# A change to a kernel

A Trainium2 kernel in Tile for eight cores. Each change is traced through the code before it is run; then its result is given, and at the end why.

## The inputs

From the reference program:

~~~python
kernel_name = 'mk_conv_attn_hybrid_d2_conv_nchw256_r2_8e67aa'
~~~

The reference program's inputs, by name, type and shape, before any split over the cores:

~~~text
x: bfloat16 [2, 128, 32, 32]
L0_conv_gn_weight: bfloat16 [128]
L0_conv_gn_bias: bfloat16 [128]
L0_conv_qkv_weight: bfloat16 [384, 128]
L0_conv_out_weight: bfloat16 [128, 128]
L0_conv_out_bias: bfloat16 [128]
L1_attn_Wk: bfloat16 [128, 128]
L1_attn_bk: bfloat16 [128]
L1_attn_Wq: bfloat16 [128, 128]
L1_attn_bq: bfloat16 [128]
L1_attn_Wv: bfloat16 [128, 128]
L1_attn_bv: bfloat16 [128]
L1_attn_Wr: bfloat16 [128, 128]
L1_attn_br: bfloat16 [128]
L1_ffn_Wr: bfloat16 [128, 8]
L1_ffn_br: bfloat16 [8]
L1_ffn_ln_g: bfloat16 [8, 128]
L1_ffn_ln_b: bfloat16 [8, 128]
L1_ffn_W1: bfloat16 [8, 128, 512]
L1_ffn_b1: bfloat16 [8, 512]
L1_ffn_W2: bfloat16 [8, 512, 128]
L1_ffn_b2: bfloat16 [8, 128]
~~~

## The kernel

This version passes the check below.

~~~python
import math
import ml_dtypes
import numpy as np
import concourse.bass as bass
from concourse import mybir
AF = mybir.ActivationFunctionType
ALU = mybir.AluOpType
AX = mybir.AxisListType
BF = mybir.dt.bfloat16
F32 = mybir.dt.float32
I32 = mybir.dt.int32
RG = [list(range(8))]
EPS = 1e-5
SAFE = 1e30
HALF_BITS = int(np.float32(0.5).view(np.int32))
def input_shard_spec():
    return {}
def kernel(tc, ins, outs):
    nc = tc.nc
    out = outs[0]
    PE, ACT, DVE, POOL, SP = (mybir.EngineType.PE, mybir.EngineType.Activation, mybir.EngineType.DVE,
                              mybir.EngineType.Pool, mybir.EngineType.SP)
    eye = np.eye(128, dtype=np.float32)
    hmask = np.kron(np.eye(8), np.ones((16, 16))).astype(np.float32)
    one0 = np.zeros((128, 128), np.float32)
    one0[0, :] = 1.0
    cb = np.concatenate([eye, np.ones((128, 128), np.float32), one0, hmask], axis=1)
    cbf_d = nc.inline_tensor(cb.astype(ml_dtypes.bfloat16), name="cbf")
    gmask = np.kron(np.eye(16), np.full((8, 8), 1.0 / 8192)).astype(np.float32)
    hm4 = np.kron(np.eye(4), np.ones((32, 1))).astype(np.float32)
    cfm = np.concatenate([gmask, hm4, hm4 / math.sqrt(128.0), np.full((128, 2), -0.5, np.float32), np.full((128, 1), EPS, np.float32),
                          np.full((128, 5), 1.0, np.float32)], axis=1)
    cf_d = nc.inline_tensor(cfm, name="cf32")
    with (
        tc.sbuf_pool(name="const", bufs=1) as cp,
        tc.sbuf_pool(name="work", bufs=2) as wp,
        tc.psum_pool(name="psT", bufs=4) as psT,
        tc.psum_pool(name="psM", bufs=4) as psM,
        tc.manual_schedule(engines={PE, ACT, DVE, POOL}),
    ):
        def mm_tile(shape, dt=F32):
            return psM.tile(shape, dt, name="mm", tag="mm")
        def bank(shape):
            return psT.tile(shape, F32, name="t", tag="t")
        def nosync(a, b):
            tc.add_manual_dep(a.ins, b.ins.name,
                              mybir.DependencyInfo(mybir.DependencyClass.NoSync, mybir.DependencyReason.DATA),
                              reason="engine order")
        x_sb = [cp.tile([128, 1024], BF, name=f"x{b}") for b in range(2)]
        xv = ins["x"][:].rearrange("b c h w -> b c (h w)")
        cbf = cp.tile([128, 512], BF, name="cbf_sb")
        qkvw = cp.tile([32, 4, 3, 128], BF, name="qkvw")
        rows = cp.tile([32, 128], BF, name="rows")
        rows2 = cp.tile([32, 128], BF, name="rows2")
        row0 = cp.tile([128, 2, 128], BF, name="row0")
        cf = cp.tile([128, 144], F32, name="cf_sb")
        wsm = cp.tile([128, 5, 128], BF, name="wsm")
        w1_sb = cp.tile([128, 8, 512], BF, name="w1_sb")
        w2_sb = cp.tile([128, 8, 512], BF, name="w2_sb")
        xo = cp.tile([128, 2, 128], BF, name="xo")
        b1_sb = cp.tile([128, 512], BF, name="b1_sb")
        wr_sb = cp.tile([128, 8], BF, name="wr_sb")
        fbr = cp.tile([128, 8], BF, name="fbr")
        b2_sb = cp.tile([8, 128], BF, name="b2_sb")
        ez = [cp.tile([128, 4, 2, 48], BF, name=f"ez{b}") for b in range(2)]
        va = [cp.tile([128, 8, 17], BF, name=f"va{b}") for b in range(2)]
        identf = cp.tile([128, 128], F32, name="identf")
        wrf = cp.tile([128, 8], F32, name="wrf")
        V = [cp.tile([128, 8, 4, 33], BF, name=f"v{b}") for b in range(2)]
        ident, onesb, one0b = cbf[:, 0:128], cbf[:, 128:256], cbf[:, 256:384]
        hmask3 = cbf[:, 384:512].rearrange("p (h v) -> p h v", h=8)
        gmaskf, mhalf, epst = cf[:, 0:128], cf[:, 136:138], cf[:, 138:139]
        onesf = cf[:, 139:140]
        nc.sync.dma_start(out=x_sb[0][:], in_=xv[0])
        nc.scalar.dma_start(out=cbf[:, 0:128], in_=cbf_d[:, 0:128])
        nc.scalar.dma_start(out=qkvw[:], in_=ins["L0_conv_qkv_weight"][:].rearrange("(n t d) c -> d n t c", n=4, t=3))
        nc.scalar.preload_act_table_set("natural_log_exp_and_others")
        zz = cp.tile([128, 640], BF, name="zz")
        nc.vector.memset(zz[:], 0.0)
        def spin(n):
            w = bank([128, 512])
            for _ in range(n):
                nc.tensor.matmul(w[:], lhsT=zz[:, 0:128], rhs=zz[:, 128:640], start=True, stop=True)
        nc.vector.memset(rows[:], 0.0)
        nc.vector.memset(rows2[:], 0.0)
        nc.vector.memset(row0[:], 0.0)
        nc.vector.memset(b1_sb[:], 0.0)
        nc.sync.dma_start(out=cf[:], in_=cf_d[:])
        for i, n in enumerate(["L0_conv_gn_weight", "L0_conv_gn_bias"]):
            nc.sync.dma_start(out=rows[i : i + 1, :], in_=ins[n][:].unsqueeze(0))
        nc.sync.dma_start(out=x_sb[1][:], in_=xv[1])
        nc.sync.dma_start(out=cbf[:, 128:512], in_=cbf_d[:, 128:512])
        for i, n in enumerate(["L0_conv_out_weight", "L1_attn_Wk", "L1_attn_Wq", "L1_attn_Wv", "L1_attn_Wr"]):
            nc.sync.dma_start(out=wsm[:, i, :], in_=ins[n][:])
        nc.sync.dma_start(out=rows2[8:16, :], in_=ins["L1_ffn_ln_g"][:])
        nc.sync.dma_start(out=rows2[16:24, :], in_=ins["L1_ffn_ln_b"][:])
        nc.sync.dma_start(out=wr_sb[:], in_=ins["L1_ffn_Wr"][:])
        nc.sync.dma_start(out=fbr[:], in_=ins["L1_ffn_br"][:].unsqueeze(0).broadcast_to([128, 8]))
        nc.sync.dma_start(out=b2_sb[:], in_=ins["L1_ffn_b2"][:])
        nc.sync.dma_start(out=b1_sb[0:8, :], in_=ins["L1_ffn_b1"][:])
        for hf in range(2):
            nc.sync.dma_start(out=w1_sb[:, 4 * hf : 4 * hf + 4, :],
                              in_=ins["L1_ffn_W1"][4 * hf : 4 * hf + 4].rearrange("e d h -> d e h"))
        for hf in range(2):
            nc.sync.dma_start(out=w2_sb[:, 4 * hf : 4 * hf + 4, :].rearrange("p e (hc d) -> p e hc d", hc=4),
                              in_=ins["L1_ffn_W2"][4 * hf : 4 * hf + 4].rearrange("e (p hc) d -> p e hc d", hc=4))
        pid = nc.gpsimd.partition_id()
        for i, n in enumerate(["L1_attn_br", "L1_attn_bv"]):
            nc.gpsimd.dma_start(out=rows2[i : i + 1, :], in_=ins[n][:].unsqueeze(0))
        nc.gpsimd.dma_start(out=row0[0:1, 0, :], in_=ins["L0_conv_out_bias"][:].unsqueeze(0))
        nc.gpsimd.dma_start(out=row0[0:1, 1, :], in_=ins["L1_attn_bq"][:].unsqueeze(0))
        def own(b):
            nc.gpsimd.tensor_copy(
                out=xo[:, b, :].unsqueeze(2),
                in_=x_sb[b][:].rearrange("p (d j) -> p d j", j=8)[:, :, bass.ds(pid, 1)])
        own(0)
        def pool_fill():
            own(1)
            for b in range(2):
                nc.gpsimd.memset(V[b][:, :, :, 32:33], 1.0)
            nc.gpsimd.tensor_copy(out=identf[:], in_=ident)
        def pool_fill2():
            for b in range(2):
                nc.gpsimd.memset(ez[b][:], 0.0)
                nc.gpsimd.memset(va[b][:, :, 16:17], 1.0)
        def pool_late():
            nc.gpsimd.tensor_copy(out=wrf[:], in_=wr_sb[:])
        G = cp.tile([128, 4, 128], BF, name="G")
        wvT = cp.tile([128, 128], BF, name="wvT")
        cols = cp.tile([128, 32], F32, name="cols")
        gbb = cp.tile([128, 1], BF, name="gbb")
        beta = cp.tile([128, 5], F32, name="beta")
        INV = 1.0 / math.sqrt(128.0)
        def s_w1():
            pt = mm_tile([128, 32], BF)
            nc.tensor.transpose(pt[:], rows[:], ident[0:32, 0:32])
            nc.vector.tensor_copy(out=cols[:], in_=pt[:])
            yield
            pgm = mm_tile([128, 4, 128])
            for h in range(4):
                nc.tensor.matmul(pgm[:, h, :], lhsT=qkvw[:, h, 0, :], rhs=qkvw[:, h, 1, :], start=True, stop=True)
            pt = mm_tile([128, 4, 32], BF)
            for h in range(4):
                nc.tensor.transpose(pt[:, h, :], qkvw[:, h, 2, :], ident[0:32, 0:32])
            nc.scalar.activation(out=G[:], in_=pgm[:], func=AF.Copy, scale=INV)
            pv = pt
            nc.vector.tensor_copy(out=gbb[:], in_=cols[:, 1:2])
            nc.vector.tensor_copy(out=wvT[:], in_=pv[:].rearrange("c h d -> c (h d)"))
            yield
            pt = mm_tile([128, 5])
            nc.tensor.matmul(pt[:, 0:1], lhsT=wvT[:], rhs=gbb[:], start=True, stop=True)
            for h in range(4):
                nc.tensor.matmul(pt[:, 1 + h : 2 + h], lhsT=G[:, h, :], rhs=gbb[:], start=True, stop=True)
            yield
            nc.vector.tensor_copy(out=beta[:], in_=pt[:])
            yield
        QK, XN, ON, T1, PKQ, ALLP, QT, R2, P1 = ([None, None] for _ in range(9))
        PAY = [cp.tile([128, 18], F32, name=f"pay{b}") for b in range(2)]
        T1J = cp.tile([128, 2, 128], F32, name="t1j")
        bad = cp.tile([128, 2], F32, name="bad")
        zr = [cp.tile([128, 4], F32, name=f"zr{b}") for b in range(2)]
        PT = [cp.tile([128, 8, 4, 128], BF, name=f"pT{b}") for b in range(2)]
        JUNK = cp.tile([128, 2, 1024], BF, name="junk")
        def s_gn(b):
            mv = wp.tile([128, 2], F32, name="gmv")
            gs = wp.tile([128, 6], F32, name="gs")
            nc.scalar.activation(out=JUNK[:, 0, :], in_=x_sb[b][:], func=AF.Square, accum_out=mv[:, 1:2])
            if b == 1:
                yield
            nc.vector.tensor_scalar(out=JUNK[:, 1, :], in0=x_sb[b][:], scalar1=1.0, scalar2=0.0, op0=ALU.mult, op1=ALU.add,
                                    accum_out=mv[:, 0:1])
            yield
            pg = mm_tile([128, 2])
            nc.tensor.matmul(pg[:], lhsT=gmaskf, rhs=mv[:], start=True, stop=True)
            yield
            nc.vector.tensor_copy(out=gs[:, 0:2], in_=pg[:])
            nc.vector.scalar_tensor_tensor(out=gs[:, 2:3], in0=gs[:, 0:1], scalar=gs[:, 0:1], in1=gs[:, 1:2],
                                           op0=ALU.mult, op1=ALU.subtract)
            xno = wp.tile([128, 128], BF, name="xno")
            xn = wp.tile([128, 1024], BF, name="xn")
            qk = wp.tile([128, 4, 128], BF, name="qk")
            QK[b], XN[b] = qk, xn
            half = [(xn[:, 512 * i : 512 * i + 512], x_sb[b][:, 512 * i : 512 * i + 512]) for i in range(2)]
            if b == 0:
                nc.scalar.activation(out=gs[:, 3:4], in_=gs[:, 2:3], func=AF.Ln, scale=-1.0, bias=epst)
                nc.scalar.activation(out=gs[:, 3:4], in_=gs[:, 3:4], func=AF.Exp, scale=-0.5)
            else:
                nc.gpsimd.tensor_scalar(out=gs[:, 3:4], in0=gs[:, 2:3], scalar1=-1.0, scalar2=EPS, op0=ALU.mult, op1=ALU.add)
                nc.gpsimd.tensor_tensor(out=gs[:, 3:4], in0=gs[:, 3:4], in1=mhalf[:, 0:1], op=ALU.pow)
            yield
            nc.vector.tensor_scalar(out=gs[:, 3:4], in0=gs[:, 3:4], scalar1=cols[:, 0:1], scalar2=None, op0=ALU.mult)
            nc.vector.tensor_scalar(out=xno[:], in0=xo[:, b, :], scalar1=gs[:, 0:1], scalar2=gs[:, 3:4], op0=ALU.subtract, op1=ALU.mult)
            nc.vector.tensor_scalar(out=half[0][0], in0=half[0][1], scalar1=gs[:, 0:1], scalar2=gs[:, 3:4],
                                    op0=ALU.subtract, op1=ALU.mult)
            yield
            ps = [mm_tile([128, 1, 128]), mm_tile([128, 3, 128])]
            for h in range(4):
                nc.tensor.matmul(ps[min(h, 1)][:, max(h - 1, 0), :], lhsT=G[:, h, :], rhs=xno[:], start=True, stop=True)
            for i in range(2):
                if b == 0 and i == 0:
                    nc.scalar.activation(out=qk[:, 0, :], in_=ps[0][:, 0, :], func=AF.Identity, bias=beta[:, 1:2])
                elif i == 0:
                    nc.vector.tensor_scalar(out=qk[:, 0, :], in0=ps[0][:, 0, :], scalar1=beta[:, 1:2], scalar2=None, op0=ALU.add)
                else:
                    nc.vector.tensor_tensor(out=qk[:, 1:4, :], in0=ps[1][:],
                                            in1=beta[:, 2:5].unsqueeze(2).broadcast_to([128, 3, 128]), op=ALU.add)
            yield
            nc.vector.tensor_scalar(out=half[1][0], in0=half[1][1], scalar1=gs[:, 0:1], scalar2=gs[:, 3:4],
                                    op0=ALU.subtract, op1=ALU.mult)
            yield
        def s_v(b):
            xn, v = XN[b], V[b]
            for i in range(2):
                pv = mm_tile([128, 4, 128])
                for t in range(4):
                    kt = 4 * i + t
                    nc.tensor.matmul(pv[:, t, :], lhsT=xn[:, 128 * kt : 128 * kt + 128], rhs=wvT[:],
                                     start=True, stop=True)
                yield
                nc.vector.tensor_copy(out=v[:, 4 * i : 4 * i + 4, :, 0:32], in_=pv[:].rearrange("p t (h d) -> p t h d", h=4))
                yield
        def s_t(b):
            xn, qk = XN[b], QK[b]
            for kt in range(8):
                t = bank([128, 4, 128])
                nc.tensor.matmul(t[:], lhsT=xn[:, 128 * kt : 128 * kt + 128], rhs=qk[:], start=True, stop=True)
                nc.scalar.activation(out=PT[b][:, kt, :, :], in_=t[:], func=AF.Exp)
                yield
        def pv_mm(po, pt_sb, v, kts):
            for kt in kts:
                for h in range(4):
                    nc.tensor.matmul(po[:, h, :], lhsT=pt_sb[:, kt, h, :], rhs=v[:, kt, h, :],
                                     start=(kt == 0 and h == 0), stop=(kt == 7 and h == 3))
        def normalise(po, on):
            rc = wp.tile([128, 4], F32, name="rc")
            nc.vector.reciprocal(rc[:].unsqueeze(2), po[:, :, 32:33])
            nc.vector.tensor_tensor(out=on[:], in0=po[:, :, 0:32], in1=rc[:].unsqueeze(2).broadcast_to([128, 4, 32]), op=ALU.mult)
            return rc
        def s_pv(b):
            po = mm_tile([128, 4, 33])
            for i in range(2):
                pv_mm(po, PT[b], V[b], range(4 * i, 4 * i + 4))
                yield
            on = wp.tile([128, 4, 32], BF, name="on")
            rc = normalise(po, on)
            ON[b] = on
            yield
            nc.vector.tensor_tensor(out=zr[b][:].unsqueeze(2), in0=po[:, :, 32:33], in1=rc[:].unsqueeze(2), op=ALU.max)
            nc.vector.tensor_reduce(out=PAY[b][:, 17:18], in_=zr[b][:], axis=AX.X, op=ALU.max)
            yield
        def attn_safe(b, on, sx):
            xn, v, qk = XN[b], V[b], QK[b]
            mpad = wp.tile([128, 4, 32], F32, name="mpad", bufs=1)
            nc.vector.memset(mpad[:], 0.0)
            mh = wp.tile([128, 4, 2], F32, name="mh", bufs=1)
            for h in range(4):
                for i in range(2):
                    nc.tensor.matmul(sx[:], lhsT=qk[:, h, :], rhs=xn[:, 512 * i : 512 * i + 512],
                                     start=True, stop=True)
                    nc.vector.tensor_reduce(out=mh[:, h, i : i + 1], in_=sx[:], axis=AX.X, op=ALU.max, negate=True)
            nc.vector.tensor_tensor(out=mpad[:, :, 0:1], in0=mh[:, :, 0:1], in1=mh[:, :, 1:2], op=ALU.min)
            nc.tensor.transpose(sx[:, 0:128], mpad[:].rearrange("p h i -> p (h i)"), identf[:])
            mT = wp.tile([128, 128], BF, name="mT", bufs=1)
            nc.vector.tensor_copy(out=mT[:], in_=sx[:, 0:128])
            pt_sb = wp.tile([128, 8, 4, 128], BF, name="pT2", bufs=1)
            t = sx[:].rearrange("p (j q) -> p j q", j=4)
            for h in range(4):
                for i in range(2):
                    nc.tensor.matmul(t, lhsT=onesb[32 * h : 32 * h + 1, :],
                                     rhs=mT[32 * h : 32 * h + 1, :].unsqueeze(1).broadcast_to([1, 4, 128]),
                                     start=True, stop=False)
                    for j in range(4):
                        kt = 4 * i + j
                        nc.tensor.matmul(t[:, j, :], lhsT=xn[:, 128 * kt : 128 * kt + 128], rhs=qk[:, h, :], start=False, stop=(j == 3))
                    nc.scalar.activation(out=pt_sb[:, 4 * i : 4 * i + 4, h, :], in_=t, func=AF.Exp)
            po = sx[:, 0:132].rearrange("p (h d) -> p h d", h=4)
            pv_mm(po, pt_sb, v, range(8))
            normalise(po, on)
        wsmT = cp.tile([128, 5, 128], BF, name="wsmT")
        cols2 = cp.tile([128, 32], F32, name="cols2")
        bvb = cp.tile([128, 1], BF, name="bvb")
        dconst = cp.tile([128, 1], F32, name="dconst")
        gd = cp.tile([128, 8], F32, name="gd")
        M = cp.tile([128, 8, 128], BF, name="M")
        wt = cp.tile([128, 8, 512], BF, name="wt")
        woT, wkT, wrT = wsmT[:, 0, :], wsmT[:, 1, :], wsmT[:, 4, :]
        wqvT = wsmT[:, 2:4, :]
        def s_w2():
            pt = mm_tile([128, 5, 128], BF)
            for t in range(5):
                nc.tensor.transpose(pt[:, t, :], wsm[:, t, :], ident)
            yield
            nc.vector.tensor_copy(out=wsmT[:], in_=pt[:])
            yield
            pt = mm_tile([128, 32], BF)
            nc.tensor.transpose(pt[:], rows2[:], ident[0:32, 0:32])
            nc.vector.tensor_copy(out=cols2[:], in_=pt[:])
            nc.vector.tensor_copy(out=bvb[:], in_=cols2[:, 1:2])
            nc.gpsimd.tensor_tensor(out=gd[:], in0=cols2[:, 16:24], in1=cols2[:, 8:16], op=ALU.subtract)
            nc.gpsimd.tensor_scalar(out=gd[:], in0=gd[:], scalar1=1.0 / 128, scalar2=1.0, op0=ALU.mult, op1=ALU.mult)
            yield
            pt = mm_tile([128, 1])
            nc.tensor.matmul(pt[:], lhsT=wrT, rhs=bvb[:], start=True, stop=True)
            nc.vector.tensor_add(out=dconst[:], in0=pt[:], in1=cols2[:, 0:1])
            yield
        def s_m():
            nc.gpsimd.tensor_scalar(out=b1_sb[0:8, :], in0=b1_sb[0:8, :], scalar1=1.0 / 128, scalar2=1.0, op0=ALU.mult, op1=ALU.mult)
            for e in range(8):
                nc.gpsimd.tensor_scalar(out=M[:, e, :], in0=ident, scalar1=cols2[:, 8 + e : 9 + e], scalar2=gd[:, e : e + 1],
                                        op0=ALU.mult, op1=ALU.add)
                yield
        def s_wf():
            for e in range(8):
                pw = bank([128, 512])
                nc.tensor.matmul(pw[:], lhsT=ident[:, e : e + 1].broadcast_to([128, 128]), rhs=b1_sb[:], start=True, stop=False)
                yield
                nc.tensor.matmul(pw[:], lhsT=M[:, e, :], rhs=w1_sb[:, e, :], start=False, stop=True)
                yield
                nc.scalar.activation(out=wt[:, e, :], in_=pw[:], func=AF.Copy)
                yield
        def s_chain(b, safe=False):
            pot = mm_tile([128, 128], BF)
            nc.tensor.transpose(pot[:], ON[b][:].rearrange("p h d -> p (h d)"), ident)
            p1 = mm_tile([128, 128])
            nc.tensor.matmul(p1[:], lhsT=xo[:, b, :], rhs=ident, start=True, stop=False)
            nc.tensor.matmul(p1[:], lhsT=one0b, rhs=row0[:, 0, :], start=False, stop=False)
            oT = wp.tile([128, 128], BF, name="oT")
            nc.vector.tensor_scalar(out=oT[:], in0=pot[:], scalar1=beta[:, 0:1], scalar2=None, op0=ALU.add)
            yield
            nc.tensor.matmul(p1[:], lhsT=oT[:], rhs=woT, start=False, stop=True)
            st = wp.tile([128, 6], F32, name="st1")
            nc.vector.bn_stats(st[:], p1[:])
            mv = wp.tile([128, 2], F32, name="mv1")
            nc.vector.bn_aggr(mv[:], st[:])
            rs = wp.tile([128, 1], F32, name="rs1")
            t1 = wp.tile([128, 128], F32, name="t1")[:] if safe else T1J[:, b, :]
            T1[b], P1[b] = t1, p1
            if b == 1:
                nc.scalar.activation(out=rs[:], in_=mv[:, 1:2], func=AF.Ln, bias=epst)
                nc.scalar.activation(out=rs[:], in_=rs[:], func=AF.Exp, scale=-0.5)
            else:
                nc.vector.tensor_scalar(out=rs[:], in0=mv[:, 1:2], scalar1=EPS, scalar2=None, op0=ALU.add)
                nc.gpsimd.tensor_tensor(out=rs[:], in0=rs[:], in1=mhalf[:, 0:1], op=ALU.pow)
            yield
            tn = wp.tile([128, 128], BF, name="tn")
            nc.vector.tensor_scalar(out=tn[:], in0=p1[:], scalar1=mv[:, 0:1], scalar2=rs[:, 0:1], op0=ALU.subtract, op1=ALU.mult)
            pay = wp.tile([128, 18], F32, name="pay")[:] if safe else PAY[b][:]
            yield
            pk = mm_tile([128, 128])
            nc.tensor.matmul(pk[:], lhsT=tn[:], rhs=wkT, start=True, stop=not safe)
            pqv = mm_tile([128, 2, 128])
            nc.tensor.matmul(pqv[:], lhsT=tn[:], rhs=wqvT, start=True, stop=False)
            nc.tensor.matmul(pqv[:, 0, :], lhsT=one0b, rhs=row0[:, 1, :], start=False, stop=True)
            PKQ[b] = pqv
            if safe:
                pkT = mm_tile([128, 128])
                nc.tensor.matmul(pkT[:], lhsT=wkT, rhs=tn[:], start=True, stop=True)
                nm = wp.tile([128, 1], BF, name="nm")
                nc.vector.tensor_reduce(out=nm[:], in_=pkT[:], axis=AX.X, op=ALU.max, negate=True)
                dg = wp.tile([128, 128], BF, name="dg")
                nc.vector.tensor_scalar(out=dg[:], in0=ident, scalar1=nm[:, 0:1], scalar2=None, op0=ALU.mult)
                nc.tensor.matmul(pk[:], lhsT=onesb, rhs=dg[:], start=False, stop=True)
                nc.vector.tensor_copy(out=pay[:, 17:18], in_=nm[:])
            nc.scalar.activation(out=ez[b][:, :, :, 0:16], in_=pk[:].rearrange("p (q s i) -> p q s i", q=4, s=2), func=AF.Exp)
            nc.scalar.activation(out=va[b][:, :, 0:16], in_=pqv[:, 1, :].rearrange("p (h v) -> p h v", h=8), func=AF.Copy)
            if safe:
                nc.scalar.activation(out=t1, in_=p1[:], func=AF.Identity, bias=dconst[:, 0:1])
            yield
            ezf = ez[b][:].rearrange("p q s i -> p (q s i)")
            pc = mm_tile([128, 17])
            for s in range(2):
                for qd in range(4):
                    nc.tensor.matmul(pc[32 * qd : 32 * qd + 32, :], lhsT=ezf[:, 96 * qd + 32 * s : 96 * qd + 32 * s + 32],
                                     rhs=va[b][:, 2 * qd + s, :], start=(s == 0), stop=(s == 1))
            nc.vector.tensor_copy(out=pay[:, 0:17], in_=pc[:])
            if safe:
                ALLP[b] = xchg(pay, [128, 8, 18])
            yield
        def s_tt(b):
            nc.scalar.activation(out=T1[b], in_=P1[b][:], func=AF.Identity, bias=dconst[:, 0:1])
            yield
        def s_xc(b):
            ALLP[b] = xchg(PAY[b][:], [128, 8, 18])
            yield
        def xchg(pay, shape):
            allp = wp.tile(shape, F32, name=f"allp{shape[2]}")
            with tc.collective(replica_groups=RG, shared_outs=[allp[:]], sems=1) as cc:
                (recv,) = cc.sems
                cc.remote_dma_broadcast_einops(allp[:], pay, remote_sem=recv, repeat="R p f -> S p R f")
                cc.wait_inc(recv, 16, acquire=[allp[:]])
            return allp
        def s_q(b):
            qm = wp.tile([128, 8], F32, name="qm")
            q3 = PKQ[b][:, 0, :].rearrange("p (h c) -> p h c", h=8)
            nc.vector.tensor_reduce(out=qm[:].unsqueeze(2), in_=q3, axis=AX.X, op=ALU.max)
            yield
            qe = wp.tile([128, 8, 16], F32, name="qe")
            nc.vector.tensor_tensor(out=qe[:], in0=q3, in1=qm[:].unsqueeze(2).broadcast_to([128, 8, 16]), op=ALU.subtract)
            nc.scalar.activation(out=qe[:], in_=qe[:], func=AF.Exp)
            yield
            qs = wp.tile([128, 8], F32, name="qs")
            nc.vector.tensor_reduce(out=qs[:].unsqueeze(2), in_=qe[:], axis=AX.X, op=ALU.add)
            yield
            nc.vector.reciprocal(qs[:], qs[:])
            yield
            qn = wp.tile([128, 8, 16], BF, name="qn")
            nc.vector.tensor_tensor(out=qn[:], in0=qe[:], in1=qs[:].unsqueeze(2).broadcast_to([128, 8, 16]), op=ALU.mult)
            yield
            pqt = mm_tile([128, 128], BF)
            nc.tensor.transpose(pqt[:], qn[:].rearrange("p h c -> p (h c)"), ident)
            qT = wp.tile([128, 128], BF, name="qT")
            nc.scalar.activation(out=qT[:], in_=pqt[:], func=AF.Copy)
            QT[b] = qT
            yield
        def s_b(b):
            allp, t1 = ALLP[b], T1[b]
            cs = wp.tile([128, 18], F32, name="cs")
            nM = wp.tile([128, 1], F32, name="nM")
            nc.vector.tensor_reduce(out=nM[:], in_=allp[:, :, 17], axis=AX.X, op=ALU.min)
            w = wp.tile([128, 8], F32, name="w")
            nc.vector.tensor_scalar(out=w[:], in0=allp[:, :, 17], scalar1=-1.0, scalar2=nM[:, 0:1], op0=ALU.mult, op1=ALU.add)
            nc.scalar.activation(out=w[:], in_=w[:], func=AF.Exp)
            cw = wp.tile([128, 8, 17], F32, name="cw")
            nc.vector.tensor_tensor(out=cw[:], in0=allp[:, :, 0:17], in1=w[:].unsqueeze(2).broadcast_to([128, 8, 17]), op=ALU.mult)
            nc.vector.tensor_reduce(out=cs[:, 0:17].unsqueeze(2), in_=cw[:].rearrange("p s v -> p v s"), axis=AX.X, op=ALU.add)
            rz = wp.tile([128, 1], F32, name="rz")
            nc.vector.reciprocal(rz[:], cs[:, 16:17])
            cblk = wp.tile([128, 8, 16], BF, name="cblk")
            nc.vector.scalar_tensor_tensor(out=cblk[:], in0=cs[:, 0:16].unsqueeze(1).broadcast_to([128, 8, 16]), scalar=rz[:, 0:1],
                                           in1=hmask3, op0=ALU.mult, op1=ALU.mult)
            pa = mm_tile([128, 128])
            nc.tensor.matmul(pa[:], lhsT=cblk[:].rearrange("p h v -> p (h v)"), rhs=QT[b][:], start=True, stop=True)
            a_sb = wp.tile([128, 128], BF, name="a_sb")
            nc.vector.tensor_copy(out=a_sb[:], in_=pa[:])
            po2 = mm_tile([128, 128])
            nc.tensor.matmul(po2[:], lhsT=wrT, rhs=a_sb[:], start=True, stop=True)
            t2 = wp.tile([128, 128], F32, name="t2")
            nc.vector.tensor_add(out=t2[:], in0=po2[:], in1=t1)
            st = wp.tile([128, 6], F32, name="st2")
            nc.vector.bn_stats(st[:], t2[:])
            mv = wp.tile([128, 2], F32, name="mv2")
            nc.vector.bn_aggr(mv[:], st[:])
            ve = wp.tile([128, 2], F32, name="ve2")
            nc.vector.tensor_scalar(out=ve[:, 0:1], in0=mv[:, 1:2], scalar1=1.0 + EPS, scalar2=EPS * EPS, op0=ALU.mult, op1=ALU.add)
            nc.vector.tensor_scalar(out=ve[:, 1:2], in0=mv[:, 1:2], scalar1=1.0, scalar2=EPS, op0=ALU.mult, op1=ALU.add)
            sc = wp.tile([128, 2], F32, name="sc2")
            nc.gpsimd.tensor_tensor(out=sc[:, 0:1], in0=ve[:, 0:1], in1=mhalf[:, 0:1], op=ALU.pow)
            nc.gpsimd.tensor_tensor(out=sc[:, 1:2], in0=ve[:, 1:2], in1=mhalf[:, 0:1], op=ALU.pow)
            xf = wp.tile([128, 128], BF, name="xf")
            nc.vector.tensor_scalar(out=xf[:], in0=t2[:], scalar1=mv[:, 0:1], scalar2=sc[:, 0:1], op0=ALU.subtract, op1=ALU.mult)
            pxt = mm_tile([128, 128], BF)
            nc.tensor.transpose(pxt[:], xf[:], ident)
            u = wp.tile([128, 128], F32, name="u")
            nc.vector.tensor_scalar(out=u[:], in0=t2[:], scalar1=mv[:, 0:1], scalar2=sc[:, 1:2], op0=ALU.subtract, op1=ALU.mult)
            xT = wp.tile([128, 128], BF, name="xT")
            nc.vector.tensor_scalar(out=xT[:], in0=pxt[:], scalar1=1.0, scalar2=None, op0=ALU.add)
            R2[b] = [t2[:], u[:], xT[:], None, None]
            yield
        def s_mg(b):
            cs = wp.tile([128, 18], F32, name=f"csj{b}")
            nc.vector.tensor_reduce(out=cs[:].unsqueeze(2), in_=ALLP[b][:].rearrange("p s v -> p v s"), axis=AX.X, op=ALU.add)
            yield
            rz = wp.tile([128, 1], F32, name=f"rzj{b}")
            nc.vector.reciprocal(rz[:], cs[:, 16:17])
            yield
            cblk = wp.tile([128, 8, 16], BF, name="cblk")
            nc.vector.scalar_tensor_tensor(out=cblk[:], in0=cs[:, 0:16].unsqueeze(1).broadcast_to([128, 8, 16]), scalar=rz[:, 0:1],
                                           in1=hmask3, op0=ALU.mult, op1=ALU.mult)
            nc.gpsimd.tensor_tensor(out=bad[:, b : b + 1], in0=cs[:, 16:17], in1=rz[:], op=ALU.add)
            nc.gpsimd.tensor_tensor(out=bad[:, b : b + 1], in0=bad[:, b : b + 1], in1=cs[:, 17:18], op=ALU.add)
            yield
            pa = mm_tile([128, 128])
            asb = wp.tile([128, 128], BF, name=f"asb{b}")
            nc.tensor.matmul(pa[:], lhsT=cblk[:].rearrange("p h v -> p (h v)"), rhs=QT[b][:], start=True, stop=True)
            if b == 0:
                nc.scalar.activation(out=asb[:], in_=pa[:], func=AF.Copy)
            else:
                nc.vector.tensor_copy(out=asb[:], in_=pa[:])
            yield
            po2 = mm_tile([128, 128])
            nc.tensor.matmul(po2[:], lhsT=wrT, rhs=asb[:], start=True, stop=True)
            t2 = wp.tile([128, 128], F32, name=f"t2j{b}")
            R2[b] = [t2[:], None, None, None, None]
            nc.vector.tensor_add(out=t2[:], in0=po2[:], in1=T1J[:, b, :])
            yield
            st = wp.tile([128, 6], F32, name=f"st2j{b}")
            nc.vector.bn_stats(st[:], t2[:])
            yield
            mv = wp.tile([128, 2], F32, name=f"mv2j{b}")
            nc.vector.bn_aggr(mv[:], st[:])
            yield
            ve, vu, sc, su = (wp.tile([128, 1], F32, name=f"{n}{b}") for n in ("ve", "vu", "sc", "su"))
            nc.vector.tensor_scalar(out=ve[:], in0=mv[:, 1:2], scalar1=1.0 + EPS, scalar2=EPS * EPS, op0=ALU.mult, op1=ALU.add)
            nc.gpsimd.tensor_tensor(out=sc[:], in0=ve[:], in1=mhalf[:, 0:1], op=ALU.pow)
            nc.vector.tensor_scalar(out=vu[:], in0=mv[:, 1:2], scalar1=1.0, scalar2=EPS, op0=ALU.mult, op1=ALU.add)
            nc.gpsimd.tensor_tensor(out=su[:], in0=vu[:], in1=mhalf[:, 0:1], op=ALU.pow)
            SU[b] = su
            yield
            xf = wp.tile([128, 128], BF, name="xf")
            nc.vector.tensor_scalar(out=xf[:], in0=t2[:], scalar1=mv[:, 0:1], scalar2=sc[:, 0:1], op0=ALU.subtract, op1=ALU.mult)
            pxt = mm_tile([128, 128], BF)
            nc.tensor.transpose(pxt[:], xf[:], ident)
            yield
            xT = wp.tile([128, 128], BF, name="xT")
            nc.vector.tensor_scalar(out=xT[:], in0=pxt[:], scalar1=1.0, scalar2=None, op0=ALU.add)
            R2[b][2] = xT[:]
            yield
        SU = [None, None]
        wrc = cp.tile([128, 8], F32, name="wrc")
        def s_wc():
            ps = mm_tile([128, 8])
            nc.tensor.matmul(ps[:], lhsT=onesb, rhs=wr_sb[:], start=True, stop=True)
            nc.vector.scalar_tensor_tensor(out=wrc[:], in0=ps[:], scalar=-1.0 / 128, in1=wr_sb[:], op0=ALU.mult, op1=ALU.add)
            yield
        def s_rt(b):
            put = mm_tile([128, 128])
            nc.tensor.transpose(put[:], R2[b][0], identf[:])
            yield
            uT = wp.tile([128, 128], F32, name="uT")
            nc.scalar.activation(out=uT[:], in_=put[:], func=AF.Copy)
            yield
            pl = mm_tile([128, 8])
            nc.tensor.matmul(pl[:], lhsT=uT[:], rhs=wrc[:], start=True, stop=True)
            yield
            L, top, nb, mk, th = (wp.tile([128, n], F32, name=f"rj{i}") for i, n in enumerate((8, 8, 1, 8, 8)))
            nc.vector.scalar_tensor_tensor(out=L[:], in0=pl[:], scalar=SU[b][:, 0:1], in1=fbr[:], op0=ALU.mult, op1=ALU.add)
            yield
            nc.vector.max(top[:], L[:])
            yield
            nc.vector.tensor_scalar(out=nb[:], in0=top[:, 0:1], scalar1=top[:, 1:2], scalar2=-0.5, op0=ALU.add, op1=ALU.mult)
            nc.vector.tensor_scalar(out=mk[:], in0=L[:], scalar1=top[:, 1:2], scalar2=0.5, op0=ALU.is_ge, op1=ALU.mult)
            nc.scalar.activation(out=th[:], in_=L[:], func=AF.Tanh, bias=nb[:, 0:1])
            yield
            g = wp.tile([128, 8], F32, name="gj")
            nc.vector.scalar_tensor_tensor(out=g[:], in0=th[:], scalar=1.0, in1=mk[:], op0=ALU.add, op1=ALU.mult)
            R2[b][3] = g
            gT = wp.tile([8, 128], BF, name="gTj")
            pgt = mm_tile([8, 128])
            nc.tensor.transpose(pgt[:], g[:], identf[:])
            nc.vector.tensor_copy(out=gT[:], in_=pgt[:])
            yield
            pb = mm_tile([128, 128])
            nc.tensor.matmul(pb[:], lhsT=gT[:], rhs=b2_sb[:], start=True, stop=True)
            acc = wp.tile([128, 128], F32, name="acc")
            nc.vector.tensor_add(out=acc[:], in0=pb[:], in1=R2[b][0])
            R2[b][4] = acc
            yield
        def s_r(b):
            t2, u = R2[b][:2]
            put = mm_tile([128, 128])
            nc.tensor.transpose(put[:], u, identf[:])
            uT = wp.tile([128, 128], F32, name="uT")
            nc.vector.tensor_copy(out=uT[:], in_=put[:])
            yield
            pl = mm_tile([128, 8])
            nc.tensor.matmul(pl[:], lhsT=uT[:], rhs=wrf[:], start=True, stop=True)
            L = wp.tile([128, 8], F32, name="L")
            nc.vector.tensor_add(out=L[:], in0=pl[:], in1=fbr[:])
            top = wp.tile([128, 8], F32, name="top")
            nc.vector.max(top[:], L[:])
            nb = wp.tile([128, 1], F32, name="nb")
            nc.vector.tensor_scalar(out=nb[:], in0=top[:, 0:1], scalar1=top[:, 1:2], scalar2=-0.5, op0=ALU.add, op1=ALU.mult)
            mk = wp.tile([128, 8], F32, name="mk")
            nc.vector.tensor_scalar(out=mk[:], in0=L[:], scalar1=top[:, 1:2], scalar2=0.5, op0=ALU.is_ge, op1=ALU.mult)
            th = wp.tile([128, 8], F32, name="th")
            nc.scalar.activation(out=th[:], in_=L[:], func=AF.Tanh, bias=nb[:, 0:1])
            yield
            g = wp.tile([128, 8], F32, name="g")
            nc.vector.scalar_tensor_tensor(out=g[:], in0=th[:], scalar=1.0, in1=mk[:], op0=ALU.add, op1=ALU.mult)
            R2[b][3] = g
            pgt = mm_tile([8, 128])
            nc.tensor.transpose(pgt[:], g[:], identf[:])
            gT = wp.tile([8, 128], BF, name="gT")
            nc.vector.tensor_copy(out=gT[:], in_=pgt[:])
            yield
            pb = mm_tile([128, 128])
            nc.tensor.matmul(pb[:], lhsT=gT[:], rhs=b2_sb[:], start=True, stop=True)
            acc = wp.tile([128, 128], F32, name="acc")
            nc.vector.tensor_add(out=acc[:], in0=pb[:], in1=t2)
            R2[b][4] = acc
            yield
        HB = {}
        def s_up(b):
            xT = R2[b][2]
            for e in range(8):
                ph = bank([128, 4, 128])
                for hc in range(4):
                    nc.tensor.matmul(ph[:, hc, :], lhsT=wt[:, e, :].rearrange("c (p hc) -> c hc p", hc=4)[:, hc, :], rhs=xT,
                                     start=True, stop=True)
                hb = wp.tile([128, 4, 128], BF, name="hb", bufs=16)
                nc.scalar.activation(out=hb[:], in_=ph[:], func=AF.Gelu)
                HB[b, e] = hb
                yield
        OB = [None, None]
        def s_dn(b):
            py = {}
            for i in range(8 + LEAD[b]):
                if i < 8:
                    py[i] = mm_tile([128, 128])
                    for hc in range(4):
                        nc.tensor.matmul(py[i][:], lhsT=HB[b, i][:, hc, :], rhs=w2_sb[:, i, 128 * hc : 128 * hc + 128],
                                         start=(hc == 0), stop=(hc == 3))
                e = i - LEAD[b]
                if e < 0:
                    yield
                    continue
                g, acc = R2[b][3:5]
                if e == 1:
                    odd = wp.tile([128, 128], F32, name="odd")
                    nc.vector.tensor_scalar(out=odd[:], in0=py[e][:], scalar1=g[:, e : e + 1], scalar2=None, op0=ALU.mult)
                    yield
                    continue
                src = odd if e % 2 else acc
                dst = src
                if e >= 6:
                    dst = wp.tile([128, 128], BF, name=f"ob{e}")
                    OB[b] = (OB[b], dst) if e == 7 else dst
                nc.vector.scalar_tensor_tensor(out=dst[:], in0=py[e][:], scalar=g[:, e : e + 1], in1=src[:], op0=ALU.mult, op1=ALU.add)
                yield
        LEAD = [2, 0]
        def s_out(b):
            pf = mm_tile([128, 128])
            for i in range(2):
                nc.tensor.matmul(pf[:], lhsT=OB[b][i][:], rhs=ident, start=(i == 0), stop=(i == 1))
            fin = wp.tile([128, 128], BF, name="fin")
            nc.vector.tensor_copy(out=fin[:], in_=pf[:])
            allx = wp.tile([128, 8, 128], BF, name="allx")
            with tc.collective(replica_groups=RG, shared_outs=[allx[:]], sems=1) as cc:
                (recv,) = cc.sems
                cc.remote_dma_broadcast_einops(allx[:], fin[:], remote_sem=recv, repeat="R p f -> S p R f")
                cc.wait_inc(recv, 16, acquire=[allx[:]])
            yield
            fo = wp.tile([128, 128, 8], BF, name="fo")
            od = out[b].rearrange("c h w -> c (h w)")
            cut = 64 if b == 0 else 80
            for i, (lo, hi) in enumerate(((0, cut), (cut, 128))):
                o, a = fo[:, lo:hi, :].rearrange("p d j -> p j d"), allx[:, :, lo:hi]
                if i == 0 or b == 0:
                    nc.vector.tensor_copy(out=o, in_=a)
                else:
                    nc.scalar.activation(out=o, in_=a, func=AF.Copy)
                (nc.scalar if b and i else nc.sync).dma_start(out=od[:, 8 * lo : 8 * hi], in_=fo[:, lo:hi, :].rearrange("p d j -> p (d j)"))
            yield
        def s_flag():
            pf = mm_tile([1, 2])
            nc.tensor.matmul(pf[:], lhsT=onesf, rhs=bad[:], start=True, stop=True)
            fs = cp.tile([1, 2], F32, name="fs")
            nc.vector.tensor_copy(out=fs[:], in_=pf[:])
            fl = cp.tile([1, 1], F32, name="fl")
            nc.vector.tensor_scalar(out=fl[:], in0=fs[:, 0:1], scalar1=fs[:, 1:2], scalar2=SAFE, op0=ALU.add, op1=ALU.is_le)
            FLAG.append(fl)
            yield
            FLAG.append(nc.values_load(FLAG[0][:].bitcast(I32)))
            yield
        FLAG = []
        def s_safe():
            with tc.If(FLAG[1] < HALF_BITS):
                for b in range(2):
                    on = wp.tile([128, 4, 32], BF, name="on")
                    sx = mm_tile([128, 512])
                    attn_safe(b, on, sx)
                    ON[b] = on
                    for stage in (s_chain(b, True), s_q(b), s_b(b), s_r(b)):
                        for _ in stage:
                            pass
                    up, dn = s_up(b), s_dn(b)
                    for _ in range(8):
                        next(up), next(dn)
                    for _ in s_out(b):
                        pass
            yield
        live = {}
        def go(*names):
            for n in names:
                n, _, c = n.partition("*")
                if n not in live:
                    f, a = n.rstrip("01"), n[len(n.rstrip("01")):]
                    live[n] = globals_[f](int(a)) if a else globals_[f]()
                for _ in range(int(c or 1)):
                    next(live[n], None)
        globals_ = dict(gn=s_gn, w=s_w1, v=s_v, fl=s_flag, safe=s_safe, t=s_t, pv=s_pv, ww=s_w2, wf=s_wf, m=s_m, ch=s_chain, q=s_q, mg=s_mg, xc=s_xc, tt=s_tt, rt=s_rt, wc=s_wc,
                        r=s_r, up=s_up, dn=s_dn, out=s_out)
        spin(8)
        go("gn0*3")
        pool_fill()
        go("w*2", "gn1")
        spin(3)
        go("w", "gn0", "w", "gn0", "v0", "t0*2", "gn1*2", "t0*2", "gn0", "gn1")
        pool_fill2()
        go("v0*2", "ww", "t0", "t0", "gn1", "t0*2", "gn1", "ww", "pv0", "v0", "t1", "gn1", "ww", "t1", "v1", "m*4", "t1")
        go("pv0", "t1", "v1", "v1", "pv0*2", "t1", "ch0", "t1", "ww", "ch0", "v1", "m*4", "t1", "ch0", "t1", "pv1", "tt0", "wf*3", "pv1", "ch0", "pv1", "wf*3")
        pool_late()
        go("q0", "ch1", "pv1", "q0", "ch0", "xc0", "wf*2", "ch1", "wf", "wf*2")
        spin(1)
        go("q0", "q0", "wf", "ch1*2", "q0", "mg0", "q0", "wf*2", "mg0*2", "ch1", "xc1", "mg0", "wf", "q1*2", "tt1", "mg0", "wc")
        nc.scalar.preload_act_table_set("gelu_and_others")
        go("rt0", "wf*2", "mg0", "q1", "mg0", "q1", "mg0", "mg1", "q1", "mg1")
        spin(2)
        go("q1", "rt0", "mg0", "mg1", "mg0", "rt0", "up0", "wf", "mg1", "rt0", "up0", "rt0", "wf*2", "up0", "rt0", "mg1", "up0", "wf", "mg1", "rt0", "up0", "mg1", "mg1", "rt0", "wf*2", "dn0", "rt1*2", "up0", "wf", "dn0", "mg1", "up0", "mg1", "dn0", "up0", "dn0", "rt1", "up1", "dn0", "rt1", "dn0", "rt1", "up1", "rt1", "dn0", "up1", "dn0", "rt1", "dn0", "up1", "rt1")
        go("dn0", "up1", "dn1", "up1", "dn1", "up1", "out0", "dn1", "up1", "dn1*5")
        go("out1", "fl", "out0", "fl", "out1", "safe")
        assert all(next(g, None) is None for g in live.values())
~~~

## The check

Each version is built for the chip and then run in the instruction-level simulator with its race detector on. The run must end, and the outputs must be finite and agree with the reference within bounds. A version can fail by a data race, a semaphore race, a deadlock, NaN or inf, wrong values, a read of memory that it has not written, or a refusal by the build. The simulator fills memory that was never written with NaN and refuses most reads of bytes that still belong to an earlier tile. Tile gives a tile its slot at its first write; tiles of one tag take their slots in the order in which the code first writes them, while other ready work may be reordered; a deadlock over slots is found when the kernel is built.

## Change 1, to the kernel above

~~~diff
--- before.py
+++ after.py
@@ -34,8 +34,8 @@
     with (
         tc.sbuf_pool(name="const", bufs=1) as cp,
         tc.sbuf_pool(name="work", bufs=2) as wp,
-        tc.psum_pool(name="psT", bufs=4) as psT,
-        tc.psum_pool(name="psM", bufs=4) as psM,
+        tc.psum_pool(name="psT", bufs=3) as psT,
+        tc.psum_pool(name="psM", bufs=5) as psM,
         tc.manual_schedule(engines={PE, ACT, DVE, POOL}),
     ):
         def mm_tile(shape, dt=F32):
@@ -688,15 +688,14 @@
         go("w", "gn0", "w", "gn0", "v0", "t0*2", "gn1*2", "t0*2", "gn0", "gn1")
         pool_fill2()
         go("v0*2", "ww", "t0", "t0", "gn1", "t0*2", "gn1", "ww", "pv0", "v0", "t1", "gn1", "ww", "t1", "v1", "m*4", "t1")
-        go("pv0", "t1", "v1", "v1", "pv0*2", "t1", "ch0", "t1", "ww", "ch0", "v1", "m*4", "t1", "ch0", "t1", "pv1", "tt0", "wf*3", "pv1", "ch0", "pv1", "wf*3")
+        go("pv0", "t1", "v1", "v1", "pv0*2", "t1", "ch0", "t1", "ww", "ch0", "v1", "m*4", "t1", "ch0", "t1", "pv1", "wf*3", "pv1", "ch0", "pv1")
         pool_late()
-        go("q0", "ch1", "pv1", "q0", "ch0", "xc0", "wf*2", "ch1", "wf", "wf*2")
+        go("q0", "ch1", "ch0", "xc0", "tt0", "wf*2", "ch1", "q0", "wf", "pv1", "wf*2")
         spin(1)
-        go("q0", "q0", "wf", "ch1*2", "q0", "mg0", "q0", "wf*2", "mg0*2", "ch1", "xc1", "mg0", "wf", "q1*2", "tt1", "mg0", "wc")
+        go("q0", "wf", "ch1*2", "q0*2", "mg0", "q0", "wf*2", "mg0*2", "ch1", "xc1", "mg0", "wf", "q1*2", "tt1", "mg0", "wc", "wf*2")
         nc.scalar.preload_act_table_set("gelu_and_others")
-        go("rt0", "wf*2", "mg0", "q1", "mg0", "q1", "mg0", "mg1", "q1", "mg1")
-        spin(2)
-        go("q1", "rt0", "mg0", "mg1", "mg0", "rt0", "up0", "wf", "mg1", "rt0", "up0", "rt0", "wf*2", "up0", "rt0", "mg1", "up0", "wf", "mg1", "rt0", "up0", "mg1", "mg1", "rt0", "wf*2", "dn0", "rt1*2", "up0", "wf", "dn0", "mg1", "up0", "mg1", "dn0", "up0", "dn0", "rt1", "up1", "dn0", "rt1", "dn0", "rt1", "up1", "rt1", "dn0", "up1", "dn0", "rt1", "dn0", "up1", "rt1")
+        go("rt0", "mg0", "q1", "mg0", "q1", "mg0", "q1", "mg1", "mg1", "wf*2")
+        go("q1", "rt0", "mg0*2", "rt0", "up0", "wf", "mg1", "up0", "mg1", "wf", "rt0*2", "up0", "mg1", "wf*2", "rt0", "up0", "mg1", "wf", "mg1", "rt0", "up0", "mg1", "rt0", "rt1*2", "wf*2", "dn0", "mg1", "up0", "wf", "dn0", "mg1", "up0", "dn0", "up0", "dn0", "rt1", "up1", "dn0", "rt1", "dn0", "rt1", "up1", "rt1", "dn0", "up1", "dn0", "rt1", "dn0", "up1", "rt1")
         go("dn0", "up1", "dn1", "up1", "dn1", "up1", "out0", "dn1", "up1", "dn1*5")
         go("out1", "fl", "out0", "fl", "out1", "safe")
         assert all(next(g, None) is None for g in live.values())
~~~

### Trace

1. The diff, in order.
   - Pools: `psT` goes from 4 to 3 bufs (tag `t`), and `psM` from 4 to 5 (tag `mm`). Each tile is padded to one bank.
   - `go` line 4: `tt0` leaves, the second `wf*3` leaves, and one `pv1` moves later.
   - The line after `pool_late()`: now `q0, ch1, ch0, xc0, tt0, wf*2, ch1, q0, wf, pv1, wf*2`.
   - The line after `spin(1)`: one `q0` fewer, and `wf*2` added at the end.
   - The two lines after the gelu preload are rewritten, and `spin(2)` is removed.

2. PSUM space. 3 + 5 = 8 banks of 2 KiB, which is all of PSUM and the same sum as 4 + 4. The largest tiles are `[128, 512]` F32 (2048 B) and `pt` `[128, 5, 128]` BF (1280 B), so each takes one bank. It fits.

3. Does every generator still run its full number of steps? The final assert cannot tell, because every `yield` gives None.
   - `wf` (24): 3+2+1+2+1+2+1+2 = 14, then 2 = 16, then 1, 1, 2, 1, 2, 1 = 24.
   - `q0` (6): 1+1+1+2+1. `q1` (6): 2+3+1.
   - `mg0` (10): 1+2+1+1, then 3, then 2. `mg1` (10): 2 then eight singles.
   - `rt0` (8): 1, then 1, 1, 2, 1, 1, 1. `rt1` (8): 2 then six singles.
   - `up0` 8; `up1` 4+4; `dn0` 9+1 = 10 = 8 + LEAD; `dn1` 8.
   - `pv1` 3+1; `ch0` 4+1; `ch1` 1+1+2+1; `t1` 3+5.
   All agree, so nothing is left short.

4. `mm` slots across the moved `tt0`: can five slots run out? `p1` of batch 0 now lives from `ch0` step 1 to `tt0`. Walking line 4:
   - After `ch0` step 3: `p1_0`. Then `pv1` step 1 adds `po1`.
   - `ch0` step 4 adds `pk` and `pqv0`. `pk` ends with the `ez` Exp in the same step. Three remain: `p1_0`, `po1`, `pqv0`.
   - `ch1` step 1 writes `pot`, then `p1_1`: exactly five live.
   - `ch0` step 5 writes `pc`, a sixth tile, unless one has ended. `nc.vector.tensor_scalar(out=oT[:], in0=pot[:]` precedes it in code and needs only the transpose already issued, so `pot` ends. The count is five again.
   - `pc` ends at `nc.vector.tensor_copy(out=pay[:, 0:17], in_=pc[:])`; `tt0` ends `p1_0`.
   - `q0` step 2 ends `pqv0`, and `pv1` step 4 ends `po1`. One is left.
   With four slots this order would not fit; with five it does, at the full count.

5. Could an engine queue tie this into a cycle? PE waits at `pc` for DVE's `oT`. DVE before it holds only normalise of `po1` and the `qm` reduce on `pqv0`, whose matmuls were issued earlier on PE. No cycle. `tt0` on ACT needs only `p1_0`, whose last matmul is in `ch0` step 2, and `dconst`, from `ww` step 4.

6. Later `mm` counts.
   - `ch1` step 4: `p1_1`, `pk1`, `pqv1`; `pqt` for `q0` makes at most four even if `pk1` lingers.
   - `pc`, `pa`, `po2` and `ps` of `wc` are each drained in their own step. `q1*2` ends `pqv1`, `tt1` ends `p1_1`.
   - `put` of `rt0` is held until its step 2, with only `pqt` of `q1` between: two.
   - `pl` of `rt0` step 3 meets `pa` of `mg1`, and ends at step 4.
   - At `dn0`: `py0`, `pxt` (batch 1), `py1`; `xT` drains `pxt`; `py2` makes three, and e = 0 drains `py0`.
   - At `rt1` step 3: `py2`, `py3`, `pl`; `py4` makes four, and e = 2 drains.
   - At i = 7 there are three, and e = 5 drains `py5` before `pgt` or `pb` is written.
   The peak stays five.

7. `t` slots with three bufs. In `s_t` and `s_up`, the Exp or Gelu read follows the matmuls in the same step, so a tile never stays open. A `pw` stays open between `wf` steps 1 and 3. `pw` e2 (steps 7–9) spans `spin(1)`: two tiles. `pw` e5 (16–18) spans `up0` e0 and e1: three. `pw` e6 spans one `up0`, and e7 one. Never four at once.

8. Is each value produced before its first read in Python order and in data?
   - `s_tt(0)` reads `P1[0]`, set in `ch0` step 2; `T1J[:, 0, :]` is first read at `mg0` step 5, after it.
   - `xc0` sends `PAY[0]`: columns 0–16 come from `ch0` step 5, column 17 from `pv0` step 4. Both precede it.
   - `xc1` sends `PAY[1]`: column 17 comes from `pv1` step 4, moved later but still before `xc1`; columns 0–16 come from `ch1` step 5 directly before.
   - `ch1` step 1 reads `ON[1]`, set at `pv1` step 3, at the end of line 4.
   - `mg0` step 4 reads `QT[0]`, set at `q0` step 6, two entries earlier. `mg1` step 4 reads `QT[1]`, set by the `q1` opening the second rewritten line.
   - `rt0` step 1 reads `R2[0][0]` from `mg0` step 5; step 3 reads `wrc` from `wc`; step 4 reads `SU[0]` from `mg0` step 8. `rt1` steps 1–2 follow `mg1` step 5, and step 4 follows `SU[1]`.
   - `up0` e0 follows `mg0` step 10. Its `wt[:, e]` needs `wf` step 3(e+1): e4 is used after 21 steps, e5 after 23, e6 and e7 after 24, where 15, 18, 21 and 24 are needed. `up1` starts after `mg1` step 10.
   - `dn0` at e = 0 reads `acc` and `g`, from `rt0` steps 7 and 8.
   Nothing is read early.

9. `wp` tags with two bufs: does a moved step need a third? `rc` has two users before the safe block, and `rc1` lives to `pv1` step 4. `qe`, `qs`, `qT`, `uT`, `cblk`, `xf`, `tn` have one tile per batch before the safe block. `hb` has 16 for 16 tiles before the safe block. No tag is exceeded.

10. Does any Exp follow the gelu preload? `q1*2` and `tt1` still stand before it. After it ACT runs Copy, Tanh and Gelu, as the listed steps show.

11. Accumulation and banks. `p1_1` stays open from `ch1` step 1 to step 2 while `pc` matmuls with `start` run; `pw` stays open across `ph`. The Trainium skill says `first_mm` clears bits over one 2 KiB bank only, and each tile has its own bank, so no partial sum is lost. `spin(2)` wrote a tile nobody reads.

12. Collectives. `xc0` and `xc1` keep their order relative to each other and to `out0` and `out1`, with separate `allp18` slots. `tt0` after `xc0` touches neither `PAY` nor `allp`.

13. Weighing: the riskiest point is the `pc` write of `ch0` step 5 with five `mm` slots full, closed by the `oT` read that drains `pot` in `ch1` step 1. No fault is found, so the forecast is a pass.

Verdict before the run: it passes the check (chance of passing: 90 in 100).

### Result

The version passed the check.

## Why change 1 passed

A near version read memory that it had not written, or went out of bounds:

~~~text
concourse.bass_interp.WorkerFailure: Worker process crashed during simulation: 1 (exit code 1), 2 (exit code 1), 3 (exit code 1), 4 (exit code 1), 5 (exit code 1), 6 (exit code 1), 7 (exit code 1), 8 (exit code 1)
Worker 1 raised RuntimeError: Attempt to read data for sbuf tensor wt_189 (id: 51) accessed memory that's uninitialized
(The other workers' errors are in this exception's `raised`, and on stderr.)
~~~

From that version to this one:

~~~diff
--- before.py
+++ after.py
@@ -693,9 +693,8 @@
         go("q0", "ch1", "ch0", "xc0", "tt0", "wf*2", "ch1", "q0", "wf", "pv1", "wf*2")
         spin(1)
-        go("q0", "wf", "ch1*2", "q0*2", "mg0", "q0", "wf*2", "mg0*2", "ch1", "xc1", "mg0", "wf", "q1*2", "tt1", "mg0", "wc")
+        go("q0", "wf", "ch1*2", "q0*2", "mg0", "q0", "wf*2", "mg0*2", "ch1", "xc1", "mg0", "wf", "q1*2", "tt1", "mg0", "wc", "wf*2")
         nc.scalar.preload_act_table_set("gelu_and_others")
-        go("rt0", "wf*2", "mg0", "q1", "mg0", "q1", "mg0", "q1", "mg1", "mg1")
-        spin(2)
-        go("q1", "rt0", "mg0*2", "rt0", "up0", "mg1", "up0", "mg1", "wf", "rt0*2", "up0", "mg1", "wf*2", "rt0", "up0", "mg1", "wf", "mg1", "rt0", "up0", "mg1", "rt0", "rt1*2", "wf*2", "dn0", "mg1", "up0", "wf", "dn0", "mg1", "up0", "dn0", "up0", "dn0", "rt1", "up1", "dn0", "rt1", "dn0", "rt1", "up1", "rt1", "dn0", "up1", "dn0", "rt1", "dn0", "up1", "rt1")
+        go("rt0", "mg0", "q1", "mg0", "q1", "mg0", "q1", "mg1", "mg1", "wf*2")
+        go("q1", "rt0", "mg0*2", "rt0", "up0", "wf", "mg1", "up0", "mg1", "wf", "rt0*2", "up0", "mg1", "wf*2", "rt0", "up0", "mg1", "wf", "mg1", "rt0", "up0", "mg1", "rt0", "rt1*2", "wf*2", "dn0", "mg1", "up0", "wf", "dn0", "mg1", "up0", "dn0", "up0", "dn0", "rt1", "up1", "dn0", "rt1", "dn0", "rt1", "up1", "rt1", "dn0", "up1", "dn0", "rt1", "dn0", "up1", "rt1")
         go("dn0", "up1", "dn1", "up1", "dn1", "up1", "out0", "dn1", "up1", "dn1*5")
         go("out1", "fl", "out0", "fl", "out1", "safe")
~~~

The place that the near version broke is the count of `wf` steps against `up0`. `nc.scalar.activation(out=wt[:, e, :], in_=pw[:], func=AF.Copy)` runs at `wf` step 3(e+1), and `s_up` reads `wt[:, e, :]` at its step e+1, so e7 needs all 24 `wf` steps. Nothing in the code checks this. The final assert only asks for `next(g, None) is None`, which any `yield` gives.

In the passing version `wf` reaches 14 with the `wf*2` added after `wc` and 16 on the `rt0` line. Then e0 is read after 16, e4 after 21, e5 after 23, e6 and e7 after 24.

The near version lacks the `wf*2` after `wc` and the single `wf` after the first `up0`. Its `wf*2` on the `rt0` line brings it only to 14, and the rest to 21. So e6 is read at exactly 21, and e7 with 21 of 24 steps run. No `wf` entry follows, and the final assert's `next` runs only step 22, so `wt[:, 7, :]` is never written. The message names `wt_189` as uninitialized; it does not name the slice, and by this count e7 is the only one left unwritten. The rule is from the code's issue order and the simulator's message: a read of bytes that no issued instruction has written finds no producer to wait for.

The PSUM slots also hold: `pc` in `ch0` step 5 meets five `mm` tiles, and the `oT` read releases `pot`.

On a chip. No chip run of this version is shown, and a pass in the simulator leaves that open.

The trace in hindsight. The deciding check is step 3's total of 24 `wf` steps with step 8's position for each e; both recount correctly, and the near run confirms that this count matters. These statements are false. Step 1: the line that held `tt0` is the fifth `go` call, not line 4 (steps 4 and 8 repeat the number), and no `pv1` leaves it; the `pv1` that moves later is in the line after `pool_late()`. Step 1 also says "one `q0` fewer" after `spin(1)`, but four `q0` steps stand there in both versions; one only moves later. Step 2: the `[128, 3, 128]` F32 tile (1536 B) is larger than `pt`; it too fits one bank. Step 8: "set at `q0` step 6, two entries earlier" is five entries earlier (`q0`, `wf*2`, `mg0*2`, `ch1`, `xc1`, `mg0`); the order still holds. Step 10: "After it ACT runs Copy, Tanh and Gelu" omits the `AF.Exp` and `AF.Ln` calls that `s_safe` traces inside `tc.If`. Step 4's claim that four slots "would not fit" is not run, and unproven: `tt0` on ACT could release `p1_0` without `pc`. The pass settles that five `mm` and three `t` slots suffice in this order.

To carry over. When interleaved generator steps are reordered, count the producer's steps at each consumer's turn, as well as the totals; here an exhaustion assert that accepts any bare `yield` catches neither.
